# A change to a kernel

A Trainium2 kernel in raw Bass. Each change is traced through the code before it is run; then its result is given, and at the end why.

## The inputs

From the reference program:

~~~python
kernel_name = 'mk_flamingo_gated_d2_seqx_r8_4687a1'
~~~

The reference program's inputs, by name, type and shape:

~~~text
x: float32 [4, 256, 128]
ctx_1024: float32 [4, 512, 128]
g_xattn: float32 [2]
g_ffn: float32 [2]
L0_xattn_Wq: float32 [128, 128]
L0_xattn_bq: float32 [128]
L0_xattn_Wkv: float32 [256, 128]
L0_xattn_bkv: float32 [256]
L0_xattn_q_gamma: float32 [8]
L0_xattn_q_beta: float32 [8]
L0_xattn_k_gamma: float32 [8]
L0_xattn_k_beta: float32 [8]
L0_xattn_Wproj: float32 [128, 128]
L0_xattn_bproj: float32 [128]
L0_ffn_gate_w: float32 [8, 128]
L0_ffn_w_gate: float32 [512, 128]
L0_ffn_w_up: float32 [512, 128]
L0_ffn_w_down: float32 [128, 512]
L0_ffn_A1: float32 [8, 16, 128]
L0_ffn_B1: float32 [8, 512, 16]
L0_ffn_A3: float32 [8, 16, 128]
L0_ffn_B3: float32 [8, 512, 16]
L0_ffn_A2: float32 [8, 16, 512]
L0_ffn_B2: float32 [8, 128, 16]
L1_xattn_ln_m_g: float32 [128]
L1_xattn_ln_m_b: float32 [128]
L1_xattn_ln_l_g: float32 [128]
L1_xattn_ln_l_b: float32 [128]
L1_xattn_Wq: float32 [128, 1024]
L1_xattn_Wkv: float32 [128, 2048]
L1_xattn_Wout: float32 [1024, 128]
L1_ffn_gate_w: float32 [128, 8]
L1_ffn_gate_b: float32 [8]
L1_ffn_W1: float32 [8, 128, 512]
L1_ffn_b1: float32 [8, 512]
L1_ffn_W2: float32 [8, 512, 128]
L1_ffn_b2: float32 [8, 128]
~~~

## The kernel

This version passes the check below. Parts that the changes do not touch are left out, as marked.

~~~python
from contextlib import ExitStack
import concourse.bass as bass
from concourse import mybir
F32 = mybir.dt.float32
F32R = mybir.dt.float32r
BF16 = mybir.dt.bfloat16
I32 = mybir.dt.int32
U32 = mybir.dt.uint32
ALU = mybir.AluOpType
ACT = mybir.ActivationFunctionType
AX = mybir.AxisListType.X
P = 128
BANK = 512
SBUF_END = 229368
EPS = 1e-5
RSQRT_MAGIC = 0x5F3759DF
class Signal:
    def __init__(self, sem, per_batch, before=0):
        self.sem, self.per_batch, self.before = sem, per_batch, before
    def after(self, b, k):
        return b * self.per_batch + (self.before + k)
def flamingo(nc, t_in, out):
    x_d, ctx_d = t_in["x"], t_in["ctx_1024"]
    B, NQ, D = x_d.shape
    NC_ = ctx_d.shape[1]
    TQ, TC = NQ // P, NC_ // P
    TK = TC + TQ
    NK = NC_ + NQ
    H = 16
    D0 = D // H
    D1 = t_in["L1_xattn_Wq"].shape[1] // H
    E, R = t_in["L0_ffn_A1"].shape[:2]
    F = t_in["L0_ffn_w_gate"].shape[0]
    FC = F // P
    SCALE0 = float(D0) ** -0.5
    SCALE1 = float(D1) ** -0.5
    LORA_SCALE = 2.0
    NPART = 3
    SR = NPART * NPART * D0
    SK = 96
    G0 = (TC + TQ) * H
    NPAIR = H // 2
    QUAD = 4
    NQUAD = H // QUAD
# ... lines 45 to 48 left out
    V_COLS, O_COLS, P_COLS, K_COLS = TK * H * D1, NPAIR * NQ, 6144, H * NK
    V_AT = (SBUF_END - 4 * (V_COLS + O_COLS + P_COLS + K_COLS)) // 32 * 32
    O_AT = V_AT + 4 * V_COLS
    P_AT = O_AT + 4 * O_COLS
    KEYS_AT = P_AT + 4 * P_COLS
    assert D == P and E * R == P and NQ == 256 and NC_ == 512 and D1 == 64 and SR <= SK
    with ExitStack() as ctx:
        def sb(name, shape, dt=F32):
            return ctx.enter_context(nc.sbuf_tensor(name, shape, dt))
        signals = {}
        def signal(name, per_batch=0, before=0):
            s = Signal(ctx.enter_context(nc.semaphore(name)), per_batch, before)
            signals[name] = s
            return s
        ident = sb("ident", [P, P])
# ... lines 64 to 70 left out
        NT = 31
# ... lines 72 to 75 left out
        wkv_h = sb("wkv_h", [P, 2, NPAIR, P], F32R)
        wkv_l = sb("wkv_l", [P, 2, NPAIR, P], F32R)
# ... lines 78 to 110 left out
        keys = nc.alloc_sbuf_tensor_at("keys", [P, H, NK], F32R, offset=KEYS_AT)
# ... lines 112 to 114 left out
        area_o = nc.alloc_sbuf_tensor_at("area_o", [P, O_COLS], F32, offset=O_AT)
        area_p = nc.alloc_sbuf_tensor_at("area_p", [P, P_COLS], F32, offset=P_AT)
# ... lines 117 to 137 left out
        o0 = area_o[:, 0:NQUAD * NQ].rearrange("p (g q) -> p g q", g=NQUAD)
# ... lines 139 to 158 left out
        hid0 = area_p[:, 2048:4096].rearrange("p (j c q) -> p j c q", j=2, c=FC)
        sg = area_p[:, 4096:5120].rearrange("p (s n) -> p s n", s=2)
        zm = area_p[:, 5120:5632].rearrange("p (j t n) -> p j t n", j=2, t=TQ)
        zT = area_p[:, 5632:5888]
        dsum = area_p[:, 5888:6144].rearrange("p (t n) -> p t n", t=TQ)
        xm = area_p[:, 0:2048].rearrange("p (e q) -> p e q", e=E)
        hid1 = area_p[:, 2048:3072].rearrange("p (c q) -> p c q", c=FC)
        maskb = area_p[:, 3072:4096].bitcast(BF16).rearrange("p (t e d) -> p t e d", t=TQ, e=E)
        sel = area_p[:, 0:(E + 1) * P].rearrange("p (e d) -> p e d", d=P)
        maskp = area_p[:, 5120:5376].rearrange("p (t n) -> p t n", t=TQ)
        maskT = area_p[:, 5376:5632]
        probT = area_p[:, 5632:5888]
        ysum = area_p[:, 5888:6144].rearrange("p (t n) -> p t n", t=TQ)
        yT = area_p[:, 0:256]
        latT = area_p[:, 5888:6144]
        late_copy = area_o[:, 0:1024].rearrange("p (r n) -> p r n", r=2)
        klat_copy = area_p[:, 3072:4096].rearrange("p (r n) -> p r n", r=2)
        raw = area_v[:, 0:NT * P].rearrange("p (n d) -> p n d", n=NT)
        raw_kv = area_p[:, 0:2048].rearrange("p (a n d) -> p a n d", a=2, d=P)
        gate0_raw = area_p[0:E, 3072:3072 + P]
        raw_q = area_p[:, 2048:3072].rearrange("p (n d) -> p n d", d=P)
        ps = ctx.enter_context(nc.psum_tensor("ps", [P, 8 * BANK], F32))
        def bank(i, n=1):
            return ps[:, i * BANK:(i + n) * BANK]
        def q_bank(m):
            return bank(6 + m)[:, 0:NQ] if m < 2 else bank(6 + (m - 1) % 2)[:, NQ:2 * NQ]
        AHEAD_PAIRS = 2
        LOOP_KEYS = {0: 2, 1: 3, 2: 4, 3: 5}
        LATE_KEYS = (6, 7)
        MAX_AHEAD = 3
        ACT_STACKS = (0, 1, 2, 4, 6, 8, 10, 12, 14)
        CN_HEAD = H - 5
        STACK_BANK = (2, 3, 0, 1, 2, 3, 0, 1, 4, 5, 6, 7, 4, 5, 6, 7)
        KEY_BANK = (6, 7, 6, 7, 6, 7, 1, 5)
        V_BANK = (4, 6, 0, 2, 3, 6)
        KLAT_BANK = (3, 4, 5, 6)
        KLAT_DVE = 2
        s_first = signal("s_first")
        s_bias = signal("s_bias")
        s_raw = signal("s_raw")
        s_rawkv = signal("s_rawkv")
        s_small = signal("s_small")
        s_zero = signal("s_zero")
# ... lines 202 to 223 left out
        e_o0 = signal("e_o0", 3)
        e_route0 = signal("e_route0", 3)
        e_common = signal("e_common", 4)
        e_pre0 = signal("e_pre0", 4)
# ... lines 228 to 244 left out
        a_kH = signal("a_kH", NPAIR)
        a_kq = signal("a_kq", len(ACT_STACKS))
        a_exp0 = signal("a_exp0", 2 * H)
        a_o0 = signal("a_o0", NQUAD)
# ... lines 249 to 254 left out
        a_latH = signal("a_latH", 1)
# ... lines 256 to 273 left out
        d_max0 = signal("d_max0", H)
# ... lines 275 to 279 left out
        d_gsum = signal("d_gsum", 4)
# ... lines 281 to 284 left out
        d_latL = signal("d_latL", 1)
# ... lines 286 to 297 left out
        g_kL = signal("g_kL", len(LATE_KEYS))
        g_kLhalf = signal("g_kLhalf", len(LATE_KEYS))
# ... lines 300 to 304 left out
        DVE_STEPS, DVE_AHEAD_STEPS = 141, 67
# ... lines 306 to 313 left out
        def row(a, n):
            return a.rearrange("(o n) -> o n", o=1).to_broadcast([P, n])
        block = ctx.enter_context(nc.Block())
        @block.sync
        def _(sp):
            W = t_in
# ... lines 320 to 375 left out
            def batch(b, last):
                if not last:
                    sp.wait_ge(d_x.sem, d_x.after(b, 1))
                    sp.dma_start(x_in[:, :, :], x_v[b + 1]).then_inc(s_x.sem, 16)
                    sp.dma_start(ctx_in[:, :, :], ctx_v[b + 1]).then_inc(s_ctx.sem, 16)
                sp.wait_ge(e_pv1.sem, e_pv1.after(b, NPAIR))
                for c in range(FC):
                    sp.dma_start(w2[:, c, :].rearrange("p (e d) -> p e d", e=E),
                                 t_in["L1_ffn_W2"][:, c * P:(c + 1) * P, :].rearrange("e f d -> f e d")
                                 ).then_inc(s_w2.sem, 16)
                sp.wait_ge(d_x.sem, d_x.after(b, 4))
                sp.dma_start(out_v[b], xr[:, :, :]).then_inc(s_out.sem, 16)
# ... lines 388 to 392 left out
        def _(pool):
            pool.memset(ident[:, :], 0.0).then_inc(s_const.sem, 1)
            pool.wait_ge(s_const.sem, 1)
            pool.affine_select(out=ident[:, :], in_=ident[:, :], compare_op=ALU.not_equal, fill=1.0, base=0,
# ... lines 397 to 408 left out
            pool.tensor_copy(identb[:, :], ident[:, :])
            pool.tensor_scalar(negidentb[:, :], ident[:, :], -1.0, None, ALU.mult).then_inc(s_const.sem, 1)
            pool.memset(psum_1[:, 0, 0:1], 0.0).then_inc(g_sum.sem, 1)
            def context_ahead(n):
                pool.wait_ge(d_cn.sem, d_cn.after(n, 1))
                pool.tensor_tensor(cn[:, :, :], cn[:, :, :],
                                   lnm_g[:, :].rearrange("p (o d) -> p o d", o=1).to_broadcast([P, TC, P]),
                                   ALU.mult).then_inc(g_ahead.sem, 1)
                pool.wait_ge(g_ahead.sem, g_ahead.after(n, 1))
                pool.tensor_tensor(cn[:, :, :], cn[:, :, :],
                                   lnm_b[:, :].rearrange("p (o d) -> p o d", o=1).to_broadcast([P, TC, P]),
                                   ALU.add).then_inc(g_cn.sem, 1)
            def pad_ahead():
                pool.memset(stack[:, :, SR:SK], 0.0).then_inc(g_pad.sem, 1)
# ... lines 423 to 431 left out
            def batch(b, last):
                for h in range(H):
                    pool.wait_ge(d_max0.sem, d_max0.after(b, h + 1))
                    if h >= DG0:
                        pool.wait_ge(e_st0.sem, e_st0.after(b, 2 * (h - DG0 + 1)))
                    pool.tensor_tensor(
                        diag[:, h % DG0, :, :],
                        negidentb[:, :].rearrange("p (o q) -> p o q", o=1).to_broadcast([P, TQ, P]),
                        rowmax[:, h % RM0, :].rearrange("p (t o) -> p t o", o=1).to_broadcast([P, TQ, P]),
                        ALU.mult).then_inc(g_diag0.sem, 1)
                pool.wait_ge(g_diag0.sem, g_diag0.after(b, H))
                for n, p in enumerate(LATE_KEYS):
                    pool.wait_ge(a_kH.sem, a_kH.after(b, p + 1))
                    pool.tensor_tensor(keys[D1:P, 2 * p, 0:NC_], late_copy[0:D1, n, :], keys[0:D1, 2 * p, 0:NC_],
                                       ALU.subtract).then_inc(g_kLhalf.sem, 1)
                    pool.wait_ge(g_kLhalf.sem, g_kLhalf.after(b, n + 1))
                    pool.tensor_tensor(keys[0:D1, 2 * p + 1, 0:NC_], late_copy[D1:P, n, :],
                                       keys[D1:P, 2 * p + 1, 0:NC_], ALU.subtract).then_inc(g_kL.sem, 1)
                    pool.wait_ge(g_kL.sem, g_kL.after(b, n + 1))
                for r in range(KLAT_DVE, 4):
                    pool.wait_ge(a_klat.sem, a_klat.after(b, r + 1))
                    src = klat_copy[:, r - KLAT_DVE, :].rearrange("p (n q) -> p n q", n=2)
                    ev, od = slice(4 * r, 4 * r + 4, 2), slice(4 * r + 1, 4 * r + 4, 2)
                    pool.tensor_tensor(keys[D1:P, ev, NC_:NK], src[0:D1, :, :], keys[0:D1, ev, NC_:NK],
                                       ALU.subtract).then_inc(g_klathalf.sem, 1)
                    pool.wait_ge(g_klathalf.sem, g_klathalf.after(b, r - KLAT_DVE + 1))
                    pool.tensor_tensor(keys[0:D1, od, NC_:NK], src[D1:P, :, :], keys[D1:P, od, NC_:NK],
                                       ALU.subtract).then_inc(g_klat.sem, 1)
                    pool.wait_ge(g_klat.sem, g_klat.after(b, r - KLAT_DVE + 1))
# ... lines 461 to 488 left out
            with pool.Fori(0, B - 1) as b:
                batch(b, False)
            batch(B - 1, True)
        @block.scalar
        def _(act):
            def copy(to, of):
                return act.activation(to, of, ACT.Copy)
            def weights_out(n):
                act.wait_ge(s_wT.sem, n + 1)
                k = min(4, NT - 4 * n)
                copy(wt[:, 4 * n:4 * n + k, :].rearrange("p n d -> p (n d)"),
                     bank(6 + n % 2)[:, 0:k * P]).then_inc(s_wT_copied.sem, 1)
            def keys_high(n, p):
                act.wait_ge(e_k.sem, e_k.after(n, p + 1))
                src = bank(KEY_BANK[p])
                if p in LATE_KEYS:
                    copy(late_copy[:, LATE_KEYS.index(p), :], src)
                copy(keys[0:D1, 2 * p, 0:NC_], src[0:D1, :])
                copy(keys[D1:P, 2 * p + 1, 0:NC_], src[D1:P, :]).then_inc(a_kH.sem, 1)
            weights_out(0)
            def operands_ahead(n):
                act.wait_ge(e_ctxT.sem, e_ctxT.after(n, 1))
                copy(ctxT[:, :], bank(1)).then_inc(a_ctxT.sem, 1)
                act.wait_ge(e_xT0.sem, e_xT0.after(n, 1))
                copy(xT0[:, :], bank(0)[:, 0:NQ]).then_inc(a_xT0.sem, 1)
                act.wait_ge(e_cnT.sem, e_cnT.after(n, 1))
                copy(kv_h[:, 0:NC_], bank(2)).then_inc(a_cH.sem, 1)
            operands_ahead(0)
            act.wait_ge(s_rawkv.sem, 32)
            copy(wkv_h[:, :, :, :], raw_kv)
            copy(wq_h[:, :, :], raw_q).then_inc(s_whigh.sem, 1)
            for n in range(1, 8):
                weights_out(n)
            act.wait_ge(s_wT.sem, 9)
            copy(gate0[:, :], bank(6)[:, 0:E]).then_inc(s_wT_copied.sem, 1)
            act.wait_ge(s_small.sem, 16 * SMALL_LOADS)
            act.activation(gates[:, :], gates_raw[:, :], ACT.Tanh).then_inc(s_tanh.sem, 1)
            for p in range(AHEAD_PAIRS):
                keys_high(0, p)
            def batch(b, last):
                for n in ACT_STACKS:
                    act.wait_ge(e_kq.sem, e_kq.after(b, n + 1))
                    copy(kq[0:SK, n, :], bank(STACK_BANK[n])[0:SK, 0:384].bitcast(BF16)).then_inc(a_kq.sem, 1)
                for h in range(H):
                    if h >= PR0:
# ... lines 534 to 540 left out
                    if h % QUAD == 2 and h > QUAD:
                        g = h // QUAD - 1
                        act.wait_ge(e_pv0.sem, e_pv0.after(b, g + 1))
                        copy(o0[:, g, :], bank(6 + g % 2)[:, 0:NQ]).then_inc(a_o0.sem, 1)
                act.wait_ge(e_pv0.sem, e_pv0.after(b, NQUAD))
                copy(o0[:, NQUAD - 1, :], bank(6 + (NQUAD - 1) % 2)[:, 0:NQ]).then_inc(a_o0.sem, 1)
                def values_out(t):
                    act.wait_ge(e_v.sem, e_v.after(b, t + 1))
                    copy(v1[:, t, :], bank(V_BANK[t], 2)).then_inc(a_v.sem, 1)
                values_out(0)
                act.wait_ge(e_o0.sem, e_o0.after(b, 2))
                copy(o0_T, bank(2)[:, 0:NQ]).then_inc(a_oT.sem, 1)
                values_out(1)
                values_out(2)
                act.wait_ge(e_xT.sem, e_xT.after(b, 1))
                copy(xT[:, :], bank(4)[:, 0:NQ]).then_inc(a_xT.sem, 1)
                for n in range(4):
                    act.wait_ge(e_common.sem, e_common.after(b, n + 1))
                    if n == 2:
                        act.wait_ge(d_gap.sem, d_gap.after(b, 1))
                        act.activation(wsel[:, 1, :], wsel[:, 0, :], ACT.Exp).then_inc(a_ratio.sem, 1)
                    copy(common[:, n // 2, 2 * (n % 2):2 * (n % 2) + 2, :].rearrange("p c q -> p (c q)"),
                         bank(n)).then_inc(a_common.sem, 1)
                for s in range(4):
                    act.wait_ge(d_gsum.sem, d_gsum.after(b, s + 1))
                    act.activation(sg[:, s % 2, :], sg[:, s % 2, :], ACT.Silu).then_inc(a_silu.sem, 1)
                values_out(3)
                act.wait_ge(e_z.sem, e_z.after(b, 1))
                copy(zT, bank(6)[:, 0:NQ]).then_inc(a_zT.sem, 1)
                for p in LATE_KEYS:
                    keys_high(b, p)
                act.wait_ge(d_latT.sem, d_latT.after(b, 1))
                copy(kv_h[:, NC_:NK], latT).then_inc(a_latH.sem, 1)
                def keys_of_latents(r):
                    act.wait_ge(e_klat.sem, e_klat.after(b, r + 1))
                    src = bank(KLAT_BANK[r]).rearrange("p (n q) -> p n q", n=2)
                    if r >= KLAT_DVE:
                        copy(klat_copy[:, r - KLAT_DVE, :], bank(KLAT_BANK[r]))
                    copy(keys[0:D1, 4 * r:4 * r + 4:2, NC_:NK], src[0:D1, :, :])
                    copy(keys[D1:P, 4 * r + 1:4 * r + 4:2, NC_:NK], src[D1:P, :, :]).then_inc(a_klat.sem, 1)
                def q_high(m):
                    act.wait_ge(e_q.sem, e_q.after(b, m + 1))
                    if m >= 2:
                        act.wait_ge(e_st1.sem, e_st1.after(b, 3 * (2 * m - 2)))
                    for n in range(2):
                        for half in range(2):
                            ins = copy(q_h[half * D1:(half + 1) * D1, m % 2, n, :],
                                       q_bank(m)[n * D1:(n + 1) * D1, :])
                    ins.then_inc(a_qH.sem, 1)
# ... lines 590 to 613 left out
                act.wait_ge(e_y1.sem, e_y1.after(b, 1))
                copy(yT, bank(0)[:, 0:NQ]).then_inc(a_yT.sem, 1)
                if not last:
                    for p in range(AHEAD_PAIRS):
                        keys_high(b + 1, p)
                act.wait_ge(e_xT.sem, e_xT.after(b, 3))
                copy(xT[:, :], bank(2)[:, 0:NQ]).then_inc(a_xT.sem, 1)
                act.wait_ge(d_smax.sem, d_smax.after(b, 1))
                act.activation(probT[0:E, :], probT[0:E, :], ACT.Exp, bias=sm[:, 1:2],
                               accum_out=sm[:, 2:3]).then_inc(a_sm.sem, 1)
                act.wait_ge(e_route1.sem, e_route1.after(b, 5))
                copy(maskT, bank(3)[:, NQ:2 * NQ]).then_inc(a_maskT.sem, 1)
                act.wait_ge(s_w2.sem, s_w2.after(b, 16 * FC))
                for c in range(FC):
                    copy(w2_h[:, c, :], w2[:, c, :]).then_inc(a_w2H.sem, 1)
                for n in range(2):
                    act.wait_ge(e_pre1.sem, e_pre1.after(b, n + 1))
                    act.activation(hid1[:, 2 * n:2 * n + 2, :].rearrange("p c q -> p (c q)"), bank(2 + n),
                                   ACT.Gelu).then_inc(a_gelu.sem, 1)
                    act.wait_ge(a_gelu.sem, a_gelu.after(b, n + 1))
                    copy(hid1_h[:, 2 * n:2 * n + 2, :], hid1[:, 2 * n:2 * n + 2, :]).then_inc(a_hidH.sem, 1)
            with act.Fori(0, B - 1) as b:
                batch(b, False)
            batch(B - 1, True)
        @block.vector
        def _(dve):
# ... lines 640 to 646 left out
            def step(ins):
                count[own_signal[0]] += 1
                ins.then_inc(own_signal[0].sem, 1)
            def own():
                signal, n = own_signal
                dve.wait_ge(signal.sem, signal.after(n, count[signal]))
            def own_first():
                own()
                c = 0 if own_signal[0] is d_step else 1
                step(dve.memset(scratch[:, c:c + 1], 0.0))
            def then(ins):
                step(ins)
                own()
            def rsqrt(vh, y, t, columns=True):
                then(dve.tensor_scalar(t.bitcast(I32), vh.bitcast(I32), 1, None, ALU.arith_shift_right))
                then(dve.tensor_scalar(y.bitcast(I32), t.bitcast(I32), -1.0,
# ... lines 663 to 674 left out
            def moments_of(of, tiles, st, mo):
                for t in range(tiles):
                    step(dve.bn_stats(st[:, t, :], of[:, t, :]))
                own_first()
                for t in range(tiles):
                    step(dve.bn_aggr(mo[:, t, :], st[:, t, :]))
                own()
            def normalise(to, of, tiles, mo, r):
                for t in range(tiles):
                    ins = dve.tensor_scalar(to[:, t, :], of[:, t, :], mo[:, t, 0:1], r[:, t:t + 1],
                                            ALU.subtract, ALU.mult)
                    if t < tiles - 1:
                        step(ins)
                return ins
            def layernorm(to, of, twice=False):
                moments_of(of, TQ, stats, moments)
                vh, y, tmp = (a[:, :] for a in rs_small)
                if twice:
                    then(dve.tensor_scalar(vh, moments[:, :, 1], -0.5 * (1.0 + EPS), -0.5 * EPS * EPS,
                                           ALU.mult, ALU.add))
                else:
                    then(dve.tensor_scalar(vh, moments[:, :, 1], EPS, -0.5, ALU.add, ALU.mult))
                rsqrt(vh, y, tmp)
                return normalise(to, of, TQ, moments, y)
            def wide(a, n, m):
                return a.rearrange("p (o d) -> p o d", o=1).to_broadcast([P, n, m])
            def groups(a):
                return a.rearrange("p (g o) -> p g o", o=1).to_broadcast([P, G0, D0])
# ... lines 703 to 725 left out
            def context_low_ahead(n):
                dve.wait_ge(a_cH.sem, a_cH.after(n, 1))
                dve.tensor_tensor(kv_l[:, 0:NC_], bank(2), kv_h[:, 0:NC_], ALU.subtract).then_inc(d_cL.sem, 1)
            def qkv_ahead(n):
                held = list(own_signal)
# ... lines 731 to 747 left out
            def stack_ahead(n):
# ... lines 749 to 769 left out
                PW = NPART * D0
# ... lines 771 to 782 left out
            def keys_low(n, p):
                dve.wait_ge(a_kH.sem, a_kH.after(n, p + 1))
                src = bank(KEY_BANK[p])
                dve.tensor_tensor(keys[D1:P, 2 * p, 0:NC_], src[0:D1, :], keys[0:D1, 2 * p, 0:NC_],
                                       ALU.subtract).then_inc(d_kLhalf.sem, 1)
                dve.tensor_tensor(keys[0:D1, 2 * p + 1, 0:NC_], src[D1:P, :], keys[D1:P, 2 * p + 1, 0:NC_],
                                  ALU.subtract).then_inc(d_kL.sem, 1)
# ... lines 790 to 803 left out
            def batch(b, last):
# ... lines 805 to 811 left out
                for h in range(H):
# ... lines 813 to 815 left out
                    dve.tensor_reduce(rowmax[:, h % RM0, :],
                                      bank(2 * (h % 2), 2).rearrange("p (t k) -> p t k", t=TQ),
                                      AX, ALU.max).then_inc(d_max0.sem, 1)
                    if h - MAX_AHEAD in LOOP_KEYS:
                        keys_low(b, LOOP_KEYS[h - MAX_AHEAD])
                dve.wait_ge(e_o0.sem, e_o0.after(b, 1))
                o_ps = bank(0, 2).rearrange("p (t h c) -> p t h c", t=TQ, h=H)
                then(dve.reciprocal(rden0[:, :, :], o_ps[:, :, :, D0]))
# ... lines 824 to 831 left out
                then(dve.scalar_tensor_tensor(out=xr[:, :, :], in0=wide(bproj0[:, :], TQ, P), scalar=G_X0,
                                              in1=x_in[:, :, :], op0=ALU.mult, op1=ALU.add))
                dve.wait_ge(e_o0.sem, e_o0.after(b, 3))
                dve.scalar_tensor_tensor(out=xr[:, :, :], in0=bank(3)[:, 0:NQ].rearrange("p (t d) -> p t d", t=TQ),
                                         scalar=G_X0, in1=xr[:, :, :], op0=ALU.mult,
# ... lines 837 to 841 left out
                def top8(of):
                    own_first()
                    for t in range(TQ):
                        step(dve.max(top[:, t, :], of[:, t, :]))
                    own_first()
                    for t in range(TQ):
                        step(dve.max_index(topi[:, t, :], top[:, t, :], of[:, t, :]))
                    own()
                    then(dve.tensor_copy(topf[:, :, :], topi[:, :, :]))
# ... lines 851 to 868 left out
                then(dve.tensor_scalar(exmT[:, 1, :], bank(7)[:, NQ:2 * NQ], LORA_SCALE, None, ALU.mult))
                dve.tensor_tensor(um[:, :, 1, :], xa, exmT[:, 1:2, :].to_broadcast([P, 2, NQ]),
                                  ALU.mult).then_inc(d_um.sem, 1)
                def hidden(s):
                    dve.wait_ge(a_silu.sem, a_silu.after(b, s + 1))
                    dve.wait_ge(d_usum.sem, d_usum.after(b, s + 1))
                    dve.tensor_tensor(hid0_half(s), hid0_half(s), sg[:, s % 2, :], ALU.mult).then_inc(d_hid0.sem, 1)
                def hid0_half(s):
                    return hid0[:, s // 2, 2 * (s % 2):2 * (s % 2) + 2, :].rearrange("p c q -> p (c q)")
                for s in range(4):
                    x_part = common[:, :, 2 * (s % 2):2 * (s % 2) + 2, :].rearrange("p u c q -> p u (c q)")
                    dve.wait_ge(e_pre0.sem, e_pre0.after(b, s + 1))
                    if s >= 2:
                        dve.wait_ge(d_hid0.sem, d_hid0.after(b, s - 1))
                    dve.tensor_tensor(sg[:, s % 2, :], bank(2 * (s % 2)), x_part[:, 0, :],
                                      ALU.add).then_inc(d_gsum.sem, 1)
                    dve.tensor_tensor(hid0_half(s), bank(2 * (s % 2) + 1), x_part[:, 1, :],
                                      ALU.add).then_inc(d_usum.sem, 1)
                    if s >= 1:
# ... lines 888 to 914 left out
                dve.wait_ge(d_x.sem, d_x.after(b, 2))
                layernorm(xn, xr, twice=True).then_inc(d_xn.sem, 1)
                dve.wait_ge(e_xT.sem, e_xT.after(b, 2))
                dve.tensor_scalar(latT, bank(0)[:, 0:NQ], lnl_g[:, :], lnl_b[:, :],
                                  ALU.mult, ALU.add).then_inc(d_latT.sem, 1)
                dve.wait_ge(d_latT.sem, d_latT.after(b, 1))
                dve.wait_ge(a_latH.sem, a_latH.after(b, 1))
                dve.tensor_tensor(kv_l[:, NC_:NK], latT, kv_h[:, NC_:NK], ALU.subtract).then_inc(d_latL.sem, 1)
                def keys_of_latents(r):
                    dve.wait_ge(a_klat.sem, a_klat.after(b, r + 1))
                    src = bank(KLAT_BANK[r]).rearrange("p (n q) -> p n q", n=2)
                    ev, od = slice(4 * r, 4 * r + 4, 2), slice(4 * r + 1, 4 * r + 4, 2)
                    step(dve.tensor_tensor(keys[D1:P, ev, NC_:NK], src[0:D1, :, :], keys[0:D1, ev, NC_:NK],
                                           ALU.subtract))
                    dve.tensor_tensor(keys[0:D1, od, NC_:NK], src[D1:P, :, :], keys[D1:P, od, NC_:NK],
                                      ALU.subtract).then_inc(d_klat.sem, 1)
                def q_low(m):
                    dve.wait_ge(a_qH.sem, a_qH.after(b, m + 1))
                    for n in range(2):
                        for half in range(2):
                            lo, hi = half * D1, (half + 1) * D1
                            ins = dve.tensor_tensor(q_l[lo:hi, m % 2, n, :],
                                                    q_bank(m)[n * D1:(n + 1) * D1, :],
                                                    q_h[n * D1:(n + 1) * D1, m % 2, n, :], ALU.subtract)
                            if (n, half) != (1, 1):
                                step(ins)
                    ins.then_inc(d_qL.sem, 1)
                def divide(p):
                    dve.wait_ge(e_den1.sem, e_den1.after(b, p + 1))
                    o = bank(6 + p % 2)
                    then(dve.reciprocal(o1[:, p, :], o[:, NQ:2 * NQ]))
                    dve.tensor_tensor(o1[:, p, :], o[:, 0:NQ], o1[:, p, :], ALU.mult).then_inc(d_o1.sem, 1)
                def row_max1(h):
                    dve.wait_ge(e_max1.sem, e_max1.after(b, h + 1))
                    dve.tensor_reduce(rowmax[:, h % 2, :], bank(0, 3).rearrange("p (t k) -> p t k", t=TQ),
                                      AX, ALU.max).then_inc(d_max1.sem, 1)
                    dve.wait_ge(d_max1.sem, d_max1.after(b, h + 1))
                    if h >= 2:
                        dve.wait_ge(e_st1.sem, e_st1.after(b, 3 * (h - 1)))
                    dve.tensor_tensor(
                        diag[:, h % 2, :, :],
                        negidentb[:, :].rearrange("p (o q) -> p o q", o=1).to_broadcast([P, TQ, P]),
                        rowmax[:, h % 2, :].rearrange("p (t o) -> p t o", o=1).to_broadcast([P, TQ, P]),
                        ALU.mult).then_inc(d_diag1.sem, 1)
                keys_of_latents(0)
                q_low(0)
                keys_of_latents(1)
                row_max1(0)
                q_low(1)
                for i in range(1, H + 1):
                    if i < H:
                        row_max1(i)
                    if i % 2 == 0 and i >= 6:
                        divide(i // 2 - 3)
                    if i % 2 == 0 and i // 2 + 1 < NPAIR:
                        q_low(i // 2 + 1)
                    if i in (7, 9, 11) and not last:
                        tokens_ahead(b + 1, (i - 7) // 2)
                if not last:
                    context_low_ahead(b + 1)
                divide(NPAIR - 2)
                divide(NPAIR - 1)
# ... lines 977 to 1042 left out
        def _(pe):
            def mm(o, lhsT, rhs, start=True, stop=True):
                return pe.matmul(o, lhsT, rhs, start=start, stop=stop)
            def mm_split(o, lhs_hl, rhs_hl, start=True, stop=True):
                (lh, ll), (rh, rl) = lhs_hl, rhs_hl
                mm(o, lh, rh, start, False)
                mm(o, lh, rl, False, False)
                return mm(o, ll, rh, False, stop)
            def weights_in(n):
                if n >= 2:
                    pe.wait_ge(s_wT_copied.sem, n - 1)
                for m in range(4 * n, min(4 * n + 4, NT)):
                    ins = pe.transpose(bank(6 + n % 2)[:, (m % 4) * P:(m % 4 + 1) * P], raw[:, m, :], ident[:, :])
                ins.then_inc(s_wT.sem, 1)
            def tok(a, t):
                return a[:, t * P:(t + 1) * P]
            def transpose_tiles(o, of, tiles):
                for t in range(tiles):
                    ins = pe.transpose(tok(o, t), of[:, t, :], ident[:, :])
                return ins
            def transposes_ahead(n):
                pe.wait_ge(s_ctx.sem, s_ctx.after(n, 16))
                transpose_tiles(bank(1), ctx_in, TC).then_inc(e_ctxT.sem, 1)
                pe.wait_ge(d_xn0.sem, d_xn0.after(n, 1))
                transpose_tiles(bank(0), xn0, TQ).then_inc(e_xT0.sem, 1)
            def context_ahead(n):
                pe.wait_ge(g_cn.sem, g_cn.after(n, 1))
                transpose_tiles(bank(2), cn, TC).then_inc(e_cnT.sem, 1)
            def project_keys(n, p):
                mm_split(bank(KEY_BANK[p]), (wkv_h[:, 0, p, :], wkv_l[:, 0, p, :]),
                         (kv_h[:, 0:NC_], kv_l[:, 0:NC_])).then_inc(e_k.sem, 1)
            def qkv_ahead(n):
                pe.wait_ge(a_ctxT.sem, a_ctxT.after(n, 1))
                for t in range(TC):
                    mm(bank(4, 2)[:, t * 2 * P:(t + 1) * 2 * P], tok(ctxT, t),
                       wt[:, W_K0:W_V0 + 1, :].rearrange("p n d -> p (n d)"))
                pe.wait_ge(a_xT0.sem, a_xT0.after(n, 1))
                for t in range(TQ):
                    ins = mm(tok(bank(3), t), tok(xT0, t), wt[:, W_Q0, :])
                ins.then_inc(e_qkv0.sem, 1)
# ... lines 1083 to 1092 left out
            pe.wait_ge(s_wT_copied.sem, 7)
            pe.transpose(bank(6)[:, 0:E], gate0_raw, ident[0:E, 0:E]).then_inc(s_wT.sem, 1)
            pe.wait_ge(s_wT_copied.sem, 9)
            pe.wait_ge(s_const.sem, 3)
# ... lines 1097 to 1101 left out
            def batch(b, last):
# ... lines 1103 to 1107 left out
                def stacked(n):
                    if n in ACT_STACKS:
                        pe.wait_ge(a_kq.sem, a_kq.after(b, sum(h <= n for h in ACT_STACKS)))
                    else:
                        pe.wait_ge(d_kq.sem, d_kq.after(b, sum(h not in ACT_STACKS for h in range(n + 1))))
# ... lines 1113 to 1124 left out
                def max0(h):
                    if h >= 2:
                        pe.wait_ge(d_max0.sem, d_max0.after(b, h - 1))
                    for t in range(TQ):
                        ins = mm(bank(2 * (h % 2) + t), kq[0:SK, h, NC_ + t * P:NC_ + (t + 1) * P],
                                 kq[0:SK, h, 0:NC_])
                    ins.then_inc(e_max0.sem, 1)
                def scores0(h):
                    pe.wait_ge(g_diag0.sem, g_diag0.after(b, h + 1))
                    for half in range(2):
                        if h >= 1:
                            pe.wait_ge(a_exp0.sem, a_exp0.after(b, 2 * h - 1 + half))
                        for k in (2 * half, 2 * half + 1):
                            o = bank(4 + half)[:, k % 2 * NQ:(k % 2 + 1) * NQ]
                            mm(o, kq[0:SK, h, k * P:(k + 1) * P], kq[0:SK, h, NC_:NK], True, False)
                            ins = mm(o, onesb[:, :], diag[:, h % DG0, :, :].rearrange("p t q -> p (t q)"), False, True)
                        ins.then_inc(e_st0.sem, 1)
                def values0(g, half):
                    pe.wait_ge(a_exp0.sem, a_exp0.after(b, 2 * QUAD * (g + 1)))
                    if g >= 2:
                        pe.wait_ge(a_o0.sem, a_o0.after(b, g - 1))
                    for k in (2 * half, 2 * half + 1):
                        for j in range(QUAD):
                            h = QUAD * g + j
                            ins = mm(bank(6 + g % 2)[32 * j:32 * j + 32, 0:NQ], v0[:, k, h * V0W:h * V0W + 32],
                                     p0[:, h % PR0, k, :], k == 0, k == TC - 1)
                    if half == 1:
                        ins.then_inc(e_pv0.sem, 1)
                def values_in(t, first):
                    for n in range(2):
                        ins = mm_split(bank(first + n), (tok(kv_h, t), tok(kv_l, t)),
                                       tuple(w[:, 1, 4 * n:4 * n + 4, :].rearrange("p n d -> p (n d)")
                                             for w in (wkv_h, wkv_l)))
                    ins.then_inc(e_v.sem, 1)
# ... lines 1159 to 1162 left out
                for h in range(H):
                    scores0(h)
                    if h + MAX_AHEAD < H:
                        max0(h + MAX_AHEAD)
                    if h in LOOP_KEYS:
                        p = LOOP_KEYS[h]
                        before = max(q for q in range(p) if KEY_BANK[q] == KEY_BANK[p])
                        pe.wait_ge(d_kL.sem, d_kL.after(b, before + 1))
                        project_keys(b, p)
                    if h == QUAD:
                        pe.wait_ge(d_kL.sem, d_kL.after(b, 5))
                    if h == 2 * QUAD:
                        pe.wait_ge(d_kL.sem, d_kL.after(b, NPAIR - len(LATE_KEYS)))
                    if h % QUAD <= 1 and h >= QUAD:
                        values0(h // QUAD - 1, h % QUAD)
                values0(NQUAD - 1, 0)
                values0(NQUAD - 1, 1)
                pe.wait_ge(a_o0.sem, a_o0.after(b, NQUAD))
                pe.wait_ge(d_max0.sem, d_max0.after(b, H))
                for t in range(TQ):
                    for g in range(NQUAD):
                        ins = pe.transpose(bank(t)[:, g * P:(g + 1) * P], o0[:, g, t * P:(t + 1) * P], ident[:, :])
                ins.then_inc(e_o0.sem, 1)
                values_in(0, V_BANK[0])
                pe.wait_ge(d_o0.sem, d_o0.after(b, 1))
                transpose_tiles(bank(2), o0_tok, TQ).then_inc(e_o0.sem, 1)
                values_in(1, V_BANK[1])
                pe.wait_ge(a_oT.sem, a_oT.after(b, 1))
                for t in range(TQ):
                    ins = mm(tok(bank(3), t), tok(o0_T, t), wt[:, W_PROJ, :])
                ins.then_inc(e_o0.sem, 1)
                values_in(2, V_BANK[2])
                pe.wait_ge(d_xn.sem, d_xn.after(b, 1))
                pe.wait_ge(a_v.sem, a_v.after(b, 2))
                transpose_tiles(bank(4), xn, TQ).then_inc(e_xT.sem, 1)
                pe.wait_ge(a_xT.sem, a_xT.after(b, 1))
                for t in range(TQ):
                    ins = mm(bank(5)[:, t * E:(t + 1) * E], tok(xT, t), gate0[:, :])
                ins.then_inc(e_route0.sem, 1)
                for u, w in enumerate((W_A1, W_A3)):
                    ins = mm(bank(6)[:, u * NQ:(u + 1) * NQ], wt[:, w, :], xT[:, :])
                ins.then_inc(e_route0.sem, 1)
                pe.wait_ge(a_v.sem, a_v.after(b, 3))
                for n, w in enumerate((W_GATE, W_GATE + 2, W_UP, W_UP + 2)):
                    for c in range(2):
                        ins = mm(bank(n)[:, c * NQ:(c + 1) * NQ], wt[:, w + c, :], xT[:, :])
                    ins.then_inc(e_common.sem, 1)
                pe.wait_ge(d_exm.sem, d_exm.after(b, 1))
                for j in range(2):
                    for t in range(TQ):
                        ins = pe.transpose(bank(7)[:, (j * TQ + t) * P:(j * TQ + t + 1) * P], exm[:, j, t, :],
                                           ident[:, :])
                ins.then_inc(e_route0.sem, 1)
                pe.wait_ge(a_common.sem, a_common.after(b, 4))
# ... lines 1217 to 1231 left out
                                     c == 0, c == FC - 1)
                    ins.then_inc(e_down0.sem, 1)
                values_in(3, V_BANK[3])
                pe.wait_ge(d_zm.sem, d_zm.after(b, 1))
                transpose_tiles(bank(6), zm[:, 0, :, :], TQ).then_inc(e_z.sem, 1)
                pe.wait_ge(a_zT.sem, a_zT.after(b, 1))
                for t in range(TQ):
                    ins = mm(tok(bank(7), t), tok(zT, t), wt[:, W_B2, :])
                ins.then_inc(e_z.sem, 1)
                for p in LATE_KEYS:
                    project_keys(b, p)
                pe.wait_ge(d_xn.sem, d_xn.after(b, 2))
                transpose_tiles(bank(0), xn, TQ).then_inc(e_xT.sem, 1)
                pe.wait_ge(d_latL.sem, d_latL.after(b, 1))
                lat = (kv_h[:, NC_:NK], kv_l[:, NC_:NK])
                def keys_of_latents(r):
                    for n in range(2):
                        ins = mm_split(bank(KLAT_BANK[r])[:, n * NQ:(n + 1) * NQ],
                                       (wkv_h[:, 0, 2 * r + n, :], wkv_l[:, 0, 2 * r + n, :]), lat)
                    ins.then_inc(e_klat.sem, 1)
                def project_q(m):
                    mm_split(q_bank(m), (wq_h[:, m, :], wq_l[:, m, :]), lat).then_inc(e_q.sem, 1)
                def max1(h):
                    pe.wait_ge(d_qL.sem, d_qL.after(b, h // 2 + 1))
                    if h == 0:
                        pe.wait_ge(a_kH.sem, a_kH.after(b, NPAIR))
                    if h // 2 in LATE_KEYS and h % 2 == 0:
                        pe.wait_ge(g_kL.sem, g_kL.after(b, LATE_KEYS.index(h // 2) + 1))
                    if h % 4 == 0 and h // 4 >= KLAT_DVE:
                        pe.wait_ge(g_klat.sem, g_klat.after(b, h // 4 - KLAT_DVE + 1))
# ... lines 1262 to 1271 left out
                keys_of_latents(1)
                pe.wait_ge(a_kH.sem, a_kH.after(b, NPAIR))
                keys_of_latents(2)
                pe.wait_ge(d_klat.sem, d_klat.after(b, 1))
# ... lines 1276 to 1295 left out
                def values1(p):
                    pe.wait_ge(a_exp1.sem, a_exp1.after(b, 3 * (2 * p + 2)))
                    pe.wait_ge(d_qL.sem, d_qL.after(b, min(p + 2, NPAIR)))
                    pe.wait_ge(a_v.sem, a_v.after(b, TK))
                    if p >= 2:
                        pe.wait_ge(d_o1.sem, d_o1.after(b, p - 1))
                    for k in range(TK):
                        for j in range(2):
                            h = 2 * p + j
                            ins = mm(bank(6 + p % 2)[j * D1:(j + 1) * D1, 0:NQ], v1[:, k, h * D1:(h + 1) * D1],
                                     p1[:, h % PR1, k * NQ:(k + 1) * NQ], k == 0, k == TK - 1)
                    ins.then_inc(e_pv1.sem, 1)
                def sums1(p):
                    pe.wait_ge(d_qL.sem, d_qL.after(b, min(p + 4, NPAIR)))
                    if p < NPAIR - 1:
                        pe.wait_ge(g_sum.sem, g_sum.after(b, 2 * p + 2))
                        for j in range(2):
                            ins = mm(bank(6 + p % 2)[j * D1:(j + 1) * D1, NQ:2 * NQ], onesf[:, :], psum_1[:, j, :])
                    else:
                        for k in range(TK):
                            for j in range(2):
                                ins = mm(bank(6 + p % 2)[j * D1:(j + 1) * D1, NQ:2 * NQ], onesf[:, :],
                                         p1[:, (2 * p + j) % PR1, k * NQ:(k + 1) * NQ], k == 0, k == TK - 1)
                    ins.then_inc(e_den1.sem, 1)
# ... lines 1320 to 1410 left out
FIRST_LOADS = 3
BIAS_LOADS = 8
RAW_LOADS = 16
SMALL_LOADS = 11
_INS = ['x', 'ctx_1024', 'g_xattn', 'g_ffn', 'L0_xattn_Wq', 'L0_xattn_bq', 'L0_xattn_Wkv', 'L0_xattn_bkv',
# ... lines 1416 to 1420 left out
_OUT = ((4, 256, 128), 'float32')
def kernel(**inputs):
# ... lines 1423 to 1428 left out
    for name in _INS:
        a = _np.ascontiguousarray(inputs[name])
        arrays[f"in_{name}_dram"] = a
        args[name] = nc.dram_tensor(f"in_{name}_dram", a.shape, _mybir.dt.from_np(a.dtype), kind="ExternalInput").ap()
    out = nc.dram_tensor("out_0_dram", _OUT[0], _mybir.dt.from_np(_np.dtype(_OUT[1])), kind="ExternalOutput").ap()
# ... lines 1434 to 1437 left out
~~~

## The check

Each version is built for the chip and then run in the instruction-level simulator with its race detector on. The run must end, and the outputs must be finite and agree with the reference within bounds. A version can fail by a data race, a semaphore race, a deadlock, NaN or inf, wrong values, a read of memory that it has not written, or a refusal by the build. The simulator fills memory that was never written with NaN and refuses most reads of bytes that still belong to an earlier tile.

## Change 1, to the kernel above

~~~diff
--- before.py
+++ after.py
@@ -171,7 +171,7 @@
         ysum = area_p[:, 5888:6144].rearrange("p (t n) -> p t n", t=TQ)
         yT = area_p[:, 0:256]
         latT = area_p[:, 5888:6144]
-        late_copy = area_o[:, 0:1024].rearrange("p (r n) -> p r n", r=2)
+        late_copy = (area_p[:, 4096:4608], area_o[:, 0:512], area_o[:, 512:1024])
         klat_copy = area_p[:, 3072:4096].rearrange("p (r n) -> p r n", r=2)
         raw = area_v[:, 0:NT * P].rearrange("p (n d) -> p n d", n=NT)
         raw_kv = area_p[:, 0:2048].rearrange("p (a n d) -> p a n d", a=2, d=P)
@@ -183,13 +183,13 @@
         def q_bank(m):
             return bank(6 + m)[:, 0:NQ] if m < 2 else bank(6 + (m - 1) % 2)[:, NQ:2 * NQ]
         AHEAD_PAIRS = 2
-        LOOP_KEYS = {0: 2, 1: 3, 2: 4, 3: 5}
-        LATE_KEYS = (6, 7)
+        LOOP_KEYS = {0: 2, 1: 3, 2: 4}
+        LATE_KEYS = (5, 6, 7)
         MAX_AHEAD = 3
         ACT_STACKS = (0, 1, 2, 4, 6, 8, 10, 12, 14)
         CN_HEAD = H - 5
         STACK_BANK = (2, 3, 0, 1, 2, 3, 0, 1, 4, 5, 6, 7, 4, 5, 6, 7)
-        KEY_BANK = (6, 7, 6, 7, 6, 7, 1, 5)
+        KEY_BANK = (6, 7, 6, 7, 6, 2, 1, 5)
         V_BANK = (4, 6, 0, 2, 3, 6)
         KLAT_BANK = (3, 4, 5, 6)
         KLAT_DVE = 2
@@ -442,10 +442,10 @@
                 pool.wait_ge(g_diag0.sem, g_diag0.after(b, H))
                 for n, p in enumerate(LATE_KEYS):
                     pool.wait_ge(a_kH.sem, a_kH.after(b, p + 1))
-                    pool.tensor_tensor(keys[D1:P, 2 * p, 0:NC_], late_copy[0:D1, n, :], keys[0:D1, 2 * p, 0:NC_],
+                    pool.tensor_tensor(keys[D1:P, 2 * p, 0:NC_], late_copy[n][0:D1, :], keys[0:D1, 2 * p, 0:NC_],
                                        ALU.subtract).then_inc(g_kLhalf.sem, 1)
                     pool.wait_ge(g_kLhalf.sem, g_kLhalf.after(b, n + 1))
-                    pool.tensor_tensor(keys[0:D1, 2 * p + 1, 0:NC_], late_copy[D1:P, n, :],
+                    pool.tensor_tensor(keys[0:D1, 2 * p + 1, 0:NC_], late_copy[n][D1:P, :],
                                        keys[D1:P, 2 * p + 1, 0:NC_], ALU.subtract).then_inc(g_kL.sem, 1)
                     pool.wait_ge(g_kL.sem, g_kL.after(b, n + 1))
                 for r in range(KLAT_DVE, 4):
@@ -502,7 +502,7 @@
                 act.wait_ge(e_k.sem, e_k.after(n, p + 1))
                 src = bank(KEY_BANK[p])
                 if p in LATE_KEYS:
-                    copy(late_copy[:, LATE_KEYS.index(p), :], src)
+                    copy(late_copy[LATE_KEYS.index(p)], src)
                 copy(keys[0:D1, 2 * p, 0:NC_], src[0:D1, :])
                 copy(keys[D1:P, 2 * p + 1, 0:NC_], src[D1:P, :]).then_inc(a_kH.sem, 1)
             weights_out(0)
@@ -552,6 +552,7 @@
                 copy(o0_T, bank(2)[:, 0:NQ]).then_inc(a_oT.sem, 1)
                 values_out(1)
                 values_out(2)
+                keys_high(b, LATE_KEYS[0])
                 act.wait_ge(e_xT.sem, e_xT.after(b, 1))
                 copy(xT[:, :], bank(4)[:, 0:NQ]).then_inc(a_xT.sem, 1)
                 for n in range(4):
@@ -567,7 +568,7 @@
                 values_out(3)
                 act.wait_ge(e_z.sem, e_z.after(b, 1))
                 copy(zT, bank(6)[:, 0:NQ]).then_inc(a_zT.sem, 1)
-                for p in LATE_KEYS:
+                for p in LATE_KEYS[1:]:
                     keys_high(b, p)
                 act.wait_ge(d_latT.sem, d_latT.after(b, 1))
                 copy(kv_h[:, NC_:NK], latT).then_inc(a_latH.sem, 1)
@@ -1175,14 +1176,18 @@
                         pe.wait_ge(d_kL.sem, d_kL.after(b, NPAIR - len(LATE_KEYS)))
                     if h % QUAD <= 1 and h >= QUAD:
                         values0(h // QUAD - 1, h % QUAD)
+                def outputs0(g):
+                    for t in range(TQ):
+                        ins = pe.transpose(bank(t)[:, g * P:(g + 1) * P], o0[:, g, t * P:(t + 1) * P], ident[:, :])
+                    return ins
+                pe.wait_ge(a_o0.sem, a_o0.after(b, NQUAD - 1))
+                pe.wait_ge(d_max0.sem, d_max0.after(b, H))
+                for g in range(NQUAD - 1):
+                    outputs0(g)
                 values0(NQUAD - 1, 0)
                 values0(NQUAD - 1, 1)
                 pe.wait_ge(a_o0.sem, a_o0.after(b, NQUAD))
-                pe.wait_ge(d_max0.sem, d_max0.after(b, H))
-                for t in range(TQ):
-                    for g in range(NQUAD):
-                        ins = pe.transpose(bank(t)[:, g * P:(g + 1) * P], o0[:, g, t * P:(t + 1) * P], ident[:, :])
-                ins.then_inc(e_o0.sem, 1)
+                outputs0(NQUAD - 1).then_inc(e_o0.sem, 1)
                 values_in(0, V_BANK[0])
                 pe.wait_ge(d_o0.sem, d_o0.after(b, 1))
                 transpose_tiles(bank(2), o0_tok, TQ).then_inc(e_o0.sem, 1)
@@ -1192,6 +1197,7 @@
                     ins = mm(tok(bank(3), t), tok(o0_T, t), wt[:, W_PROJ, :])
                 ins.then_inc(e_o0.sem, 1)
                 values_in(2, V_BANK[2])
+                project_keys(b, LATE_KEYS[0])
                 pe.wait_ge(d_xn.sem, d_xn.after(b, 1))
                 pe.wait_ge(a_v.sem, a_v.after(b, 2))
                 transpose_tiles(bank(4), xn, TQ).then_inc(e_xT.sem, 1)
@@ -1202,6 +1208,7 @@
                 for u, w in enumerate((W_A1, W_A3)):
                     ins = mm(bank(6)[:, u * NQ:(u + 1) * NQ], wt[:, w, :], xT[:, :])
                 ins.then_inc(e_route0.sem, 1)
+                pe.wait_ge(a_kH.sem, a_kH.after(b, LATE_KEYS[0] + 1))
                 pe.wait_ge(a_v.sem, a_v.after(b, 3))
                 for n, w in enumerate((W_GATE, W_GATE + 2, W_UP, W_UP + 2)):
                     for c in range(2):
@@ -1238,7 +1245,7 @@
                 for t in range(TQ):
                     ins = mm(tok(bank(7), t), tok(zT, t), wt[:, W_B2, :])
                 ins.then_inc(e_z.sem, 1)
-                for p in LATE_KEYS:
+                for p in LATE_KEYS[1:]:
                     project_keys(b, p)
                 pe.wait_ge(d_xn.sem, d_xn.after(b, 2))
                 transpose_tiles(bank(0), xn, TQ).then_inc(e_xT.sem, 1)
~~~

### Trace

1. The hunks, in order.
 - `late_copy` becomes three 512-column pieces: `area_p[:, 4096:4608]`, `area_o[:, 0:512]` and `area_o[:, 512:1024]`.
 - `LOOP_KEYS` loses pair 5, `LATE_KEYS` becomes (5, 6, 7), and `KEY_BANK[5]` moves from bank 7 to bank 2. `per_batch` of `g_kL` and `g_kLhalf` becomes 3.
 - The Pool subtraction reads `late_copy[n]`. The index changes form and the loop has three trips.
 - ACT `keys_high` writes `late_copy[LATE_KEYS.index(p)]`.
 - ACT gains `keys_high(b, 5)` after `values_out(2)`, and the later loop handles 6 and 7.
 - PE transposes groups 0..2 of `o0` into banks 0 and 1 before `values0(3, ...)`, and group 3 after.
 - PE gains `project_keys(b, 5)` after `values_in(2, 0)`, plus a wait on `a_kH` at 6 before the four common products. The later PE loop handles 6 and 7.

2. Counts of the key semaphores. PE projects 0 and 1 ahead, 2, 3 and 4 at h = 0, 1, 2, then 5, 6, 7, so `e_k` still rises in pair order to 8. `keys_high(b, 5)` waits `e_k.after(b, 6)`, which is met by the sixth projection. `a_kH` reaches 6 there. DVE calls `keys_low` for 2, 3 and 4 at h = 3, 4, 5, making `d_kL` 5 in a batch if the ahead part gives two; that part and the declaration of `d_kL` are left out. PE waits `d_kL.after(b, 5)` at h = 4 and `after(b, 8 - 3)` at h = 8. Both ask for 5. The ACT loop calls for pairs 2..4 lie in left-out lines.

3. Does PE at h = 4 wait on something DVE cannot reach? DVE's trip 5 needs `max0(5)`, issued by PE at h = 2, and `a_kH` at 5. PE's fifth projection is issued at h = 2 too. Neither depends on PE passing h = 4, so the wait does not close a cycle in the printed code.

4. Banks 0 and 1 in the early transposes. Who may still read them? The row maxima of DVE alternate over banks 0..1 and 2..3. The wait `pe.wait_ge(d_max0.sem, d_max0.after(b, H))` now stands before the first `outputs0`, so all sixteen maxima are finished. `o0` groups 0..2 are written by ACT at h = 6, 10 and 14, and `a_o0.after(b, NQUAD - 1)` is 3. The copy for g = 2 needs `e_pv0` at 3, from `values0(2, 1)` at h = 13, which PE issues before the wait. There is no cycle. Group 3 goes to columns 384..511 of each bank after `a_o0` at 4. The interleaved `values0(3)` writes bank 7, and transposes do not accumulate. DVE reads the banks only after `e_o0` at 1, attached to the last transpose, and matmuls complete in program order by the Trainium skill's TensorE page. This place closes.

5. Bank 2 for pair 5. It held the transposed `o0_tok`. ACT copies it to `o0_T` with `a_oT`, and PE waits `a_oT.after(b, 1)` before the projection matmuls, hence before `project_keys(b, 5)`. The next writer of bank 2 is the common product n = 2, behind `pe.wait_ge(a_kH.sem, a_kH.after(b, LATE_KEYS[0] + 1))`. ACT is bank 2's only reader, because Pool takes SBUF operands alone. `values_in(2, 0)` fills banks 0 and 1 only. DVE reads bank 3 in that stretch. No bank is shared.

6. Can ACT's new wait stall? ACT after `values_out(2)` needs `e_k` at 6. PE issues that projection right after `values_in(2)`, before waiting on `d_xn`. PE's later wait for `a_kH` at 6 follows ACT's `keys_high`, and ACT reaches `xT` after it. The order agrees on both sides, so there is no deadlock.

7. Now the new scratch, `area_p[:, 4096:4608]`. Its printed alias is `sg = area_p[:, 4096:5120].rearrange("p (s n) -> p s n", s=2)`, so piece 0 is exactly `sg[:, 0, :]`. Among the accesses to these bytes in batch b:
 - ACT write: `copy(late_copy[LATE_KEYS.index(p)], src)`, p = 5, signalled through `a_kH` = 6.
 - Pool reads: `late_copy[n][0:D1, :]` after `a_kH.after(b, 6)`, then `late_copy[n][D1:P, :]` after `g_kLhalf` = 1. Completion is announced by `g_kL` = 1.
 - DVE write: `dve.tensor_tensor(sg[:, s % 2, :], bank(2 * (s % 2)), x_part[:, 0, :], ALU.add)`, s = 0, behind `e_pre0.after(b, 1)`.
 - ACT in-place Silu on `sg[:, 0, :]` after `d_gsum` = 1, and DVE again at s = 2.

8. Is the ACT copy ordered before the DVE write? ACT raises `a_kH` to 6 on a later copy of its FIFO queue, PE waits for it before the common products, ACT evacuates those, PE waits `a_common` at 4, and the `e_pre0` products follow. That chain orders the ACT write.

9. Is the Pool read ordered before the DVE write at s = 0? The chain to `e_pre0` goes ACT to PE to DVE and never passes through Pool. The printed wait before the DVE write is `e_pre0` alone; at s = 2 it adds `d_hid0`. The printed consumers of `g_kL` are Pool itself and PE in `max1`, long after.

10. Could a left-out line supply the edge? The left-out DVE and PE lines are unchanged. In the previous version the first `g_kL` and `g_kLhalf` of a batch needed `a_kH` at 7. ACT raised that only after its four Silu steps, which wait on `d_gsum` 1..4. A DVE or PE wait for one of those ahead of s = 0 would have closed a cycle and hung the passing version. Pool work after the late loop lies behind `a_kH` at 8, now as before, so its signals come after the Silu steps as well. Signals before the loop, `g_diag0` among them, do not follow the reads. Hence no line can order the first Pool reads against DVE's first write of `sg[:, 0, :]`.

11. Does time hide it? Pool may be delayed after `a_kH` = 6 while DVE does the routing; the routing chain is long and usually leaves Pool room for two subtractions of 512 elements. Values would then likely be right. The engines have separate instruction streams that only semaphores join, so the accesses stay unordered whatever the usual timing. The same lack exists for ACT's Silu write, since its `d_gsum` comes from DVE.

12. Remaining places. Pieces 1 and 2 use the old `area_o` bytes: pairs 6 and 7 are copied after the transposes have read `o0`, and PE's `max1` waits `g_kL` at 2 and 3 for h = 12 and 14. For pair 5, `max1(10)` waits `LATE_KEYS.index(5) + 1` = 1, which covers both halves. The Pool operands `late_copy[n][0:D1, :]` are two-dimensional SBUF views with 64 partitions, of the same shape as the keys slices. `kv_h` and `kv_l` columns 0..511 are also read by the later `project_keys` of pairs 6 and 7, so they remain live for `project_keys(b, 5)`.

13. The counts, banks and transposes close. One fault remains, present in every batch: Pool's reads of `late_copy[0]` and DVE's write of `sg[:, 0, :]` touch the same bytes with nothing between them. A detector that follows semaphore order should report a data race on SBUF. Wrong values would need an unusually late Pool and rank below it. The forecast is a data race between Pool and DVE over `area_p` columns 4096..4607.

Verdict before the run: it fails with a data race (chance of passing: 8 in 100).

### Result

The version failed with a data race.

~~~text
RaceCondition: Single-core race (core 0)
WRITE(area_p_53) without proper synchronization with prior op READ(area_p_53) which is Pool instruction #41, but this WRITE is only synchronized with Pool instructions through #40.
Prior Instruction I-300 :  PL TensorTensor wait:S[a_kH]>=R[Pool_tmp_297] out=[dt.float32r@keys_50_set+794112:[[12288, 64], [1, 512]]] in=[dt.float32@area_p_53_set+4096:[[6144, 64], [1, 512]], dt.float32r@keys_50_set+7680:[[12288, 64], [1, 512]]] op=AluOpType.subtract  update:S[g_kLhalf]++1
Current Instruction I-2264 : DVE TensorTensor wait:S[e_pre0]>=R[DVE_tmp_2261] out=[dt.float32@area_p_53_set+4096:[[6144, 128], [1, 512]]] in=[dt.float32@ps_set:[[4096, 128], [1, 512]], dt.float32@area_o_52_set:[[2048, 128], [1, 512]]] op=AluOpType.add  update:S[d_gsum]++1
~~~

## Trying a fix

Step 9 found this fault: Pool instruction #41, I-300, reads `late_copy[0]` at `area_p` byte 16384 (column 4096, printed only as `+4096`), and DVE I-2264 writes `sg[:, 0, :]` there. `e_pre0` brings DVE only Pool's #40. DVE needs `g_kL` at 1, which covers both subtractions.

~~~diff
--- before.py
+++ after.py
@@ -877,4 +877,5 @@
                 def hid0_half(s):
                     return hid0[:, s // 2, 2 * (s % 2):2 * (s % 2) + 2, :].rearrange("p c q -> p (c q)")
+                dve.wait_ge(g_kL.sem, g_kL.after(b, 1))
                 for s in range(4):
                     x_part = common[:, :, 2 * (s % 2):2 * (s % 2) + 2, :].rearrange("p u c q -> p u (c q)")
~~~

`g_kL` rises to 1 only after Pool's second subtraction, which waits for the first through `g_kLhalf`, so both reads precede DVE's write and the later Silu. Pool needs only `g_diag0` and `a_kH` at 6, neither of which depends on this DVE loop, so no cycle appears. Pool's next `g_kL` increment follows its wait on the first, so the count is safe. A fault in left-out aliases or in later batches remains possible, but looks unlikely. Chance of passing: 87 in 100.

The patched version passed the check.

The run confirms that the one added wait removes the reported race and adds no deadlock; it was not run on a chip. The patch cures the fault without extra order: DVE's first write needs both reads finished. The forecast's "Pool needs only `g_diag0` and `a_kH` at 6" omits Pool's own `g_kLhalf` wait, which closes no cycle. The printed code shows no second place to mend.

## Why change 1 failed

The rule is the one in the Trainium skill's architecture overview: engines run in parallel, only semaphores order them, and unsynced access to the same memory is a real hazard. Before the change `late_copy` lay wholly in `area_o`, so Pool's late reads never touched the bytes of `sg`, and its first late pair came after ACT's four Silu steps. A chip is exposed too (not run): a late Pool could subtract from DVE's sums.

The trace in hindsight. The forecast was right. Steps 7, 9 and 10 decided it: same bytes, a chain without Pool, and an argument that no unchanged left-out line could supply the edge.

Step 5 says too much with "ACT is bank 2's only reader": that holds for pair 5's keys, but not for the whole batch, and excluding Pool does not exclude DVE. DVE's row maxima read banks 2 and 3 for odd h, and the s = 1 sum reads `bank(2 * (s % 2))`, bank 2. The maxima are ordered by `d_max0` at H and the sum comes after the common products, so the bank still closes.

Step 8's last link, from `a_common` to `e_pre0`, and step 2's ahead count rest on left-out lines. Step 11's timing is a guess that no run tests. The pass of the patched version fits the finding that this was the one fault, but does not prove each count and bank argument by itself.

To carry over. When a scratch copy moves into other bytes, or its production moves to another time, follow each reader of the copy to the next writer of the bytes. A semaphore raised by the copy's producer does not by itself cover a reader on another engine.
